# A change to a kernel

A Trainium2 kernel in raw Bass. Each change is traced through the code before it is run; then its result is given, and at the end why.

## The inputs

The reference program's inputs, by name, type and shape:

~~~text
x: float32 [3125, 96]
src: int32 [103125]
dst: int32 [103125]
edge_attr_32: float32 [103125, 32]
L0_gnn_W: float32 [3, 96, 96]
L0_gnn_att_src: float32 [3, 4, 24]
L0_gnn_att_dst: float32 [3, 4, 24]
L0_gnn_bias: float32 [3, 96]
L1_gnn_W1: float32 [96, 96]
L1_gnn_b1: float32 [96]
L1_gnn_W2: float32 [96, 96]
L1_gnn_b2: float32 [96]
L1_gnn_gamma: float32 [96]
L1_gnn_beta: float32 [96]
L1_gnn_eps: float32 [1]
L2_gnn_qW: float32 [96, 96]
L2_gnn_kW: float32 [96, 96]
L2_gnn_vW: float32 [96, 96]
L3_gnn_We: float32 [32, 96]
L3_gnn_be: float32 [96]
L3_gnn_W1: float32 [96, 96]
L3_gnn_b1: float32 [96]
L3_gnn_W2: float32 [96, 96]
L3_gnn_b2: float32 [96]
L3_gnn_gamma: float32 [96]
L3_gnn_beta: float32 [96]
~~~

## The kernel

This version passes the check below. Parts that the changes do not touch are left out, as marked.

~~~python
import math
import concourse.bass as bass
from concourse import mybir
from contextlib import ExitStack, nullcontext
N, D, E, ED, HEADS, LAYERS = 3125, 96, 103125, 32, 4, 3
DH = D // HEADS
P = 128
NT = -(-N // P)
NP = NT * P
NFULL = N // P
NREST = N - NFULL * P
ET = -(-E // P)
EREST = E - (P - 1) * ET
G = 13
# ... lines 15 to 19 left out
VW = 32
# ... lines 21 to 25 left out
TB = 16
GROUP_ROWS = TB * P
SORTED_TILES = -(-(ET + NT) // TB) * TB
SORTED_GROUPS = SORTED_TILES // TB
# ... lines 30 to 32 left out
BANK_BLOCKS = 5
# ... lines 34 to 41 left out
f32, bf16, i32, u16 = mybir.dt.float32, mybir.dt.bfloat16, mybir.dt.int32, mybir.dt.uint16
# ... lines 43 to 48 left out
    def __init__(self, eng, sem, base=0):
        self.eng, self.sem, self.base, self.n = eng, sem, base, 0
# ... lines 51 to 57 left out
def held(eng, turn, sem, value):
    if not isinstance(value, int) or value > 0:
        eng.wait_ge(sem, value)
        eng.sem_inc(turn, 1)
# ... lines 62 to 65 left out
def program(nc, a, out):
    ctx = ExitStack()
    with ctx:
        sb = lambda n, s, d=f32: ctx.enter_context(nc.sbuf_tensor(n, s, d))
# ... lines 70 to 77 left out
        ident = sb("ident", [P, P])
        y = sb("y", [P, NT, D])
        with ExitStack() as c2:
# ... lines 81 to 86 left out
            def project(layer, cur):
                with ExitStack() as c3:
                    xT = c3.enter_context(nc.sbuf_tensor(f"xT{layer}", [D, NP], f32))
                    gat_project(nc, a, layer, cur, ident, xT, hx, wext, arow, att)
                    source_rows(nc, f"sr{layer}", xT, wext, src_row)
# ... lines 92 to 123 left out
def begin(nc, a, x, ident, wext, arow, counts, edges, project):
    ctx = ExitStack()
    with ctx:
        ctx.enter_context(nc.cleanup_on_exit())
        sb = lambda n, s, d=f32: ctx.enter_context(nc.sbuf_tensor("pl" + n, s, d))
        sem = lambda n: nc.alloc_semaphore("st" + n)
# ... lines 130 to 134 left out
        earlier, before, ones = (sb(n, [P, P], bf16) for n in ("earlier", "before", "ones"))
# ... lines 136 to 140 left out
        same = sb("same", [P, G, P], bf16)
# ... lines 142 to 160 left out
        members_made, counted, hist_kept, summed, base_made, base_stored, rank_ready, rank_used, slots_made, stored = (
            sem(n) for n in ("members_made", "counted", "hist_kept", "summed", "base_made", "base_stored", "rank_ready", "rank_used", "slots_made", "stored"))
# ... lines 163 to 167 left out
        with nc.Block() as block:
            @block.sync
            def _(sp):
# ... lines 171 to 175 left out
                for ap, t in ((a["src"], src_i), (a["dst"], dst_i)):
                    for lo, hi in ((0, 112), (112, P - 1)):
                        sp.dma_start(t[lo:hi, :], ap[lo * ET:hi * ET].rearrange("(p t) -> p t", t=ET)).then_inc(loaded, 16)
# ... lines 179 to 198 left out
                sp.dma_start(edges["column"][:, :].rearrange("(p c) o -> p (c o)", p=P), column_i[:]).then_inc(stored, 16)
# ... lines 200 to 203 left out
                sp.wait_ge(rows_cleared, 16 * SORTED_GROUPS)
            @block.gpsimd
            def _(pool):
                nc.gpsimd.memset(ident[:], 0.0).then_inc(const_made, 1)
# ... lines 208 to 218 left out
            def _(dve):
# ... lines 220 to 228 left out
                nc.vector.memset(unused_row[:, :, ED:ED + 1], -1.0).then_inc(row_made, 1)
# ... lines 230 to 238 left out
            def _(pool):
                pool.wait_ge(zeroed, 16 * len(counts) * (ZEROS + 1))
                for t in range(ET):
# ... lines 242 to 246 left out
                    nc.gpsimd.indirect_dma_start(counts[t % 2][:, :], bass.IndirectOffsetOnAxis(ap=cell_slot[:, g % 2, j:j + 1], axis=0),
                                                 cell_add[:, g % 2, j:j + 1], None, compute_op=ALU.add).then_inc(added[t % 2], 16)
# ... lines 249 to 251 left out
            def _(pe):
# ... lines 253 to 268 left out
                def prefix():
# ... lines 270 to 276 left out
                    last.then_inc(summed, 1)
# ... lines 278 to 295 left out
            def _(dve):
# ... lines 297 to 302 left out
                nc.vector.scalar_tensor_tensor(cell[:], cell[:], float(NP), slot_f[:], ALU.mult, ALU.add).then_inc(cells_made, 1)
                dve.wait_ge(cells_made, 1)
                def count(g):
# ... lines 306 to 308 left out
                    nc.vector.tensor_tensor(same[:], rows[:, 0:G * P].rearrange("p (t c) -> p t c", c=P),
                                            key.unsqueeze(2).to_broadcast([P, G, P]), ALU.is_equal).then_inc(rows_free, 1)
# ... lines 311 to 324 left out
                def members():
# ... lines 326 to 332 left out
                    nc.vector.tensor_tensor(member[:], block_f[:].unsqueeze(2).to_broadcast([P, ET, NT]), block_id[:].unsqueeze(1).to_broadcast([P, ET, NT]),
                                            ALU.is_equal).then_inc(members_made, 1)
# ... lines 335 to 340 left out
                def bases():
                    dve.wait_ge(summed, 1)
# ... lines 343 to 351 left out
                    nc.vector.scalar_tensor_tensor(base[:], first_tile[:].unsqueeze(1).to_broadcast([P, T_CHUNKS, NT]), float(P),
                                                   psB[:, 0:T_CHUNKS * NT].rearrange("p (c b) -> p c b", b=NT), ALU.mult, ALU.add).then_inc(base_made, 1)
# ... lines 354 to 370 left out
                for g in range(NG):
# ... lines 372 to 380 left out
                    if g == RANKS_AT + len(pieces):
# ... lines 382 to 386 left out
                        nc.vector.tensor_tensor(block_i[:], block_i[:], part_i[:], ALU.add).then_inc(slots_made, 1)
def transpose_and_project(nc, tag, cur, ident, xT, project=None, outer=None, entry=None):
    ctx = ExitStack()
    with ctx:
        if outer is None:
            ctx.enter_context(nc.cleanup_on_exit())
        sb = lambda n, s, d=f32: ctx.enter_context(nc.sbuf_tensor(tag + n, s, d))
        sem = lambda n: nc.alloc_semaphore(tag + n)
# ... lines 395 to 398 left out
        with (nullcontext(outer) if outer else nc.Block()) as block:
            more = project(ctx, block, sem, sb) if project else None
            @block.tensor
            def _(pe):
# ... lines 403 to 410 left out
                if more:
                    weights, width, ready, keep = more
# ... lines 413 to 422 left out
            def _(act):
                for n, (t, k) in enumerate(groups):
                    act.wait_ge(turned, n + 1)
                    nc.scalar.activation(xT[:, t * P:(t + k) * P], psT[:, n % 2, 0:k * P], ACT.Copy).then_inc(evacuated, 1)
            if more:
                @block.vector
                def _(dve):
                    weights, width, ready, keep = more
# ... lines 431 to 433 left out
                    for n, (t, k) in enumerate(groups):
                        dve.wait_ge(projected, n + 1)
                        keep.group(psH[:, n % 2, 0:k * width].rearrange("p (t w) -> p t w", w=width), t, k).then_inc(kept, 1)
# ... lines 437 to 440 left out
def gat_project(nc, a, layer, cur, ident, xT, hx, wext, arow, att, outer=None, entry=None):
    WE = D + 2 * HEADS
    def project(ctx, block, sem, sb):
        prod = sb("prod", [D, 2, D])
        w_loaded, steps, weights_made = (sem(n) for n in ("w_loaded", "steps", "weights_made"))
        if layer:
            @block.sync
            def _(sp):
                load_gat_weights(sp, a, layer, wext, arow, w_loaded)
        def start(dve):
            if layer:
                dve.wait_ge(w_loaded, 48)
            step = Chain(dve, steps)
            for k in range(2):
                step(nc.vector.tensor_tensor(prod[:, k, :], wext[:, 0:D], arow[:, k, :], ALU.mult))
                nc.vector.reduce_sum(wext[:, D + k * HEADS:D + (k + 1) * HEADS], prod[:, k, :].rearrange("p (h c) -> p h c", c=DH),
                                     axis=AX.X).then_inc(weights_made, 1)
            nc.vector.memset(hx[:, :, :, VC:VW], 0.0)
            step(nc.vector.memset(hx[:, :, :, DH:VC], 1.0))
        def group(ps, t, k):
            for j in range(k):
                nc.vector.tensor_copy(hx[:, t + j, :, 0:DH], ps[:, j, 0:D].rearrange("p (h c) -> p h c", c=DH))
            return nc.vector.tensor_copy(att[:, t:t + k, :], ps[:, :, D:WE])
        return wext[:], WE, lambda pe: pe.wait_ge(weights_made, 2), Keep(start, group)
    return transpose_and_project(nc, f"gp{layer}", cur, ident, xT, project, outer, entry)
def make_tables(nc, a, ident, halves_rows, log_counts, edges):
    ctx = ExitStack()
    with ctx:
        ctx.enter_context(nc.cleanup_on_exit())
        sb = lambda n, s, d=f32: ctx.enter_context(nc.sbuf_tensor("mt" + n, s, d))
        sem = lambda n: nc.alloc_semaphore("mt" + n)
        RING = 3
# ... lines 473 to 478 left out
        loaded = [sem(f"loaded{k}") for k in range(RING)]
        logs_stored = [sem(f"logs_stored{k}") for k in range(OUTS)]
        tiny_made, summed, turned, log_made, logs_made = (sem(n) for n in ("tiny_made", "summed", "turned", "log_made", "logs_made"))
        pieces = [(j, k) for j in range(NB) for k in range(NB)]
        scatter, _ = edge_scatter(nc, ctx, a, edges, "mts", *TABLE_GROUPS)
        with nc.Block() as block:
# ... lines 485 to 489 left out
            def _(sp):
# ... lines 491 to 494 left out
                for n, (j, k) in enumerate(pieces):
                    if n >= RING:
                        sp.wait_ge(summed, n - RING + 1)
                    for w, part in enumerate(halves_rows):
                        sp.dma_start(half[:, n % RING, w], part[k * BW:(k + 1) * BW, j * BW:(j + 1) * BW].rearrange("(t p) c -> p t c", p=P)).then_inc(loaded[n % RING], 16)
# ... lines 500 to 507 left out
            def _(pe):
                for n in range(len(pieces)):
                    pe.wait_ge(summed, n + 1)
# ... lines 511 to 528 left out
            def _(dve):
                nc.vector.memset(tiny[:], TINY).then_inc(tiny_made, 1)
                def add_parts(n):
                    dve.wait_ge(loaded[n % RING], 32 * (n // RING + 1))
                    if n >= OUTS:
                        dve.wait_ge(turned, BT * (n - OUTS + 1))
                    nc.vector.tensor_tensor(cnt[:, n % OUTS], half[:, n % RING, 0], half[:, n % RING, 1], ALU.add).then_inc(summed, 1)
# ... lines 536 to 541 left out
def source_rows(nc, tag, xT, wext, src_row, outer=None, projected=None):
    ctx = ExitStack()
    with ctx:
        if outer is None:
            ctx.enter_context(nc.cleanup_on_exit())
        sem = lambda n: nc.alloc_semaphore(tag + n)
# ... lines 548 to 550 left out
        with (nullcontext(outer) if outer else nc.Block()) as block:
            @block.tensor
            def _(pe):
                if projected:
                    pe.wait_ge(*projected)
                for n, (h, c, m) in enumerate(chunks):
                    if n >= 4:
                        pe.wait_ge(row_kept, n - 3)
                    nc.tensor.matmul(ps[:, n % 4, 0:m], wext[:, D + h:D + h + 1].to_broadcast([D, P]), xT[:, c:c + m], start=True, stop=True).then_inc(row_ready, 1)
            @block.scalar
            def _(act):
                for n, (h, c, m) in enumerate(chunks):
                    act.wait_ge(row_ready, n + 1)
                    nc.scalar.activation(src_row[:, h, c:c + m], ps[:, n % 4, 0:m], ACT.Copy, scale=1.0 - SLOPE).then_inc(row_kept, 1)
    return row_kept, len(chunks)
def edge_scatter(nc, ctx, a, edges, tag, first, last):
    sb = lambda n, s, d=f32: ctx.enter_context(nc.sbuf_tensor(tag + n, s, d))
    sem = lambda n: nc.alloc_semaphore(tag + n)
    STAGES = 2
# ... lines 570 to 572 left out
    feat = sb("feat", [P, STAGES, G, ED])
# ... lines 574 to 577 left out
    def steps(pool):
        pool.dma_start(slot[:], edges["slot"][:, first * G:last * G]).then_inc(tables_loaded, 16)
        pool.dma_start(ends[:], edges["ends"][:, first * G:last * G, :]).then_inc(tables_loaded, 16)
        nc.gpsimd.memset(feat[:], 0.0).then_inc(feat_cleared, 1)
# ... lines 582 to 586 left out
        def load(i):
# ... lines 588 to 591 left out
            pool.dma_start(rows[0:P - 1, :], most[:, g * G * ED:(g + 1) * G * ED]).then_inc(feat_loaded[k], 16)
            n = min(G, EREST - g * G)
            if n > 0:
                pool.dma_start(rows[P - 1:P, 0:n * ED], rest[:, g * G * ED:(g * G + n) * ED]).then_inc(feat_loaded[k], 16)
        load(0)
        pool.wait_ge(tables_loaded, 32)
        for i in range(count):
# ... lines 599 to 604 left out
            nc.gpsimd.tensor_copy(stage[:, k, :, 0:ED], feat[:, k, :, :]).then_inc(staged, 1)
            nc.gpsimd.tensor_copy(stage[:, k, :, ED:RW], ends[:, i * G:(i + 1) * G, :]).then_inc(staged, 1)
# ... lines 607 to 614 left out
def gat_attend(nc, a, layer, ident, hx, att, src_row, log_counts, y, edges):
    ctx = ExitStack()
    tag = f"ga{layer}"
    with ctx:
        ctx.enter_context(nc.cleanup_on_exit())
        sb = lambda n, s, d=f32: ctx.enter_context(nc.sbuf_tensor(tag + n, s, d))
        sem = lambda n: nc.alloc_semaphore(tag + n)
# ... lines 622 to 626 left out
        RUN_TILES = (9, 8, 8)
        RUN_FIRST = (0, 9, 17)
        RW_MAX = RUN_TILES[0] * P
        FOUR = P // VW
# ... lines 631 to 641 left out
        CHUNKS = len(RUN_TILES)
# ... lines 643 to 716 left out
        with nc.Block() as block:
            @block.sync
            def _(sp):
                sp.dma_start(bias[:], bcast_rows(a["L0_gnn_bias"][layer], P)).then_inc(bias_loaded, 16)
                for _, _, load in loads:
# ... lines 722 to 725 left out
                    else:
# ... lines 727 to 729 left out
                        row, first, width = (block_first[j] + q) * P, RUN_FIRST[c] * P, RUN_TILES[c] * P
                        sp.dma_start(mask[:, k, 0:width], log_counts[row:row + P, first:first + width]).then_inc(mask_loaded[k], 16)
            @block.gpsimd
            def _(pool):
                scattering = scatter(pool)
                def add_masks(r):
                    j, c, h = runs[r]
                    first, width = RUN_FIRST[c] * P, RUN_TILES[c] * P
                    for i, q in enumerate(added_tiles(j)):
                        row = (block_first[j] + q) * P
                        pool.wait_ge(clamped, add_count[r] + i + 1)
                        pool.dma_start(logit[:, r % L_BUFS, q, 0:width], log_counts[row:row + P, first:first + width], accum_op=ALU.add).then_inc(mask_added[r % L_BUFS], 16)
# ... lines 742 to 753 left out
            def _(dve):
                nc.vector.reduce_sum(fold[:], ident[:].rearrange("p (e c) -> p c e", c=VW), axis=AX.X).then_inc(fold_made, 1)
                nc.vector.tensor_scalar(src_fifth[:], att[:, :, 0:HEADS], SLOPE, None, ALU.mult)
                nc.vector.tensor_scalar(least[:], att[:, :, HEADS:2 * HEADS], -(1.0 - SLOPE), None, ALU.mult)
                nc.vector.tensor_scalar(dst_less[:], att[:, :, HEADS:2 * HEADS], -1.0 / (1.0 - SLOPE), None, ALU.add).then_inc(setup, 1)
                dve.wait_ge(setup, 1)
                def maximum(n):
# ... lines 761 to 766 left out
                    nc.vector.tensor_tensor_reduce(out=unused[:], in0=near[:, f, :], in1=src_row[:, h, f * HALF:(f + 1) * HALF], scale=1.0, scalar=LOWEST,
                                                   op0=ALU.add, op1=ALU.max, accum_out=top[:, q, h, f:f + 1]).then_inc(max_done, 1)
                def columns(j):
# ... lines 770 to 774 left out
                    step(nc.vector.scalar_tensor_tensor(col[:, 0, 0:nt, :], col[:, 0, 0:nt, :], 1.0 / (1.0 - SLOPE), dst_less[:, tiles, :], ALU.mult, ALU.add))
                    step(nc.vector.scalar_tensor_tensor(col[:, 1, 0:nt, :], col[:, 0, 0:nt, :], SLOPE, col[:, 0, 0:nt, :], ALU.mult, ALU.max))
                    step(nc.vector.tensor_tensor(dst_bias[:, j % 2, 0:nt, :], att[:, tiles, HEADS:2 * HEADS], col[:, 1, 0:nt, :], ALU.subtract))
                    step(nc.vector.tensor_tensor(low_bias[:, j % 2, 0:nt, :], dst_bias[:, j % 2, 0:nt, :], least[:, tiles, :], ALU.add))
                def clamp(r, q):
# ... lines 780 to 783 left out
                    nc.vector.tensor_scalar(logit[:, r % L_BUFS, q, 0:width], src_row[:, h, first:first + width], dst_bias[:, j % 2, q, h:h + 1],
                                            low_bias[:, j % 2, q, h:h + 1], ALU.add, ALU.max).then_inc(clamped, 1)
                def finish_logit(r, q):
# ... lines 787 to 790 left out
                    nc.vector.scalar_tensor_tensor(part, src_row[:, h, first:first + width], least[:, block_first[j] + q, h:h + 1], part, ALU.max, ALU.add).then_inc(logit_ready, 1)
                def output(j):
# ... lines 793 to 796 left out
                    step(nc.vector.tensor_scalar(rden[:, 0:nt, :], psT[:, 0:nt, :, DH], 1e-16, None, ALU.add))
                    step(nc.vector.reciprocal(rden[:, 0:nt, :], rden[:, 0:nt, :]))
                    step(nc.vector.tensor_tensor(yb.rearrange("p q (h c) -> p q h c", h=HEADS), psT[:, 0:nt, :, 0:DH],
                                                 rden[:, 0:nt, :].unsqueeze(3).to_broadcast([P, nt, HEADS, DH]), ALU.mult))
                    step(nc.vector.tensor_tensor(yb, yb, bias[:].unsqueeze(1).to_broadcast([P, nt, D]), ALU.add))
# ... lines 802 to 833 left out
            def _(act):
# ... lines 835 to 844 left out
                def keep_output(r):
# ... lines 846 to 849 left out
                    nc.scalar.activation(o_sb[:, h, 0:width], psO[:, h, 0:width], ACT.Copy).then_inc(o_kept, 1)
# ... lines 851 to 853 left out
                for u, (r, t) in enumerate(units):
                    j, c, h = runs[r]
                    if r + AHEAD < len(runs):
                        for at, q in zip(BIAS_AT, kept_tiles(runs[r + AHEAD][0])):
                            if t == at:
# ... lines 859 to 864 left out
                    if t == LAG + 1 and r and runs[r - 1][1] == CHUNKS - 1:
# ... lines 866 to 868 left out
            def _(pe):
# ... lines 870 to 877 left out
                def values(v):
# ... lines 879 to 886 left out
                    for w in range(v - t % FOUR, v + 1):
                        s = units[w][1]
                        row = (s % FOUR) * VW
                        last = nc.tensor.matmul(psO[row:row + VW, h, 0:width], hx[:, tile(r, s), h, :], prob[:, w % P_BUFS, 0:width],
                                                start=(c == 0 and s < FOUR), stop=(c == CHUNKS - 1 and s + FOUR >= RUN_TILES[c]),
                                                skip_group_check=True, tile_position=(0, row))
                    last.then_inc(prob_used, 1 + t % FOUR)
                for u in range(len(units) + LAG):
                    if u < len(units):
# ... lines 896 to 902 left out
                        for q in range(BLOCK_TILES[j]):
                            last = nc.tensor.transpose(psE[:, u % E_BUFS, q * P:(q + 1) * P], logit[:, r % L_BUFS, q, t * P:(t + 1) * P], ident[:])
# ... lines 905 to 910 left out
def layer_norm(nc, tag, x, y):
    ctx = ExitStack()
    with ctx:
        ctx.enter_context(nc.cleanup_on_exit())
        sb = lambda n, s, d=f32: ctx.enter_context(nc.sbuf_tensor(tag + n, s, d))
        sem = lambda n: nc.alloc_semaphore(tag + n)
        mean, var = sb("mean", [P, NT]), sb("var", [P, NT])
        steps, var_ready, std_ready = (sem(n) for n in ("steps", "var_ready", "std_ready"))
        with nc.Block() as block:
            @block.vector
            def _(dve):
                step = Chain(dve, steps)
                over = lambda t: t[:].unsqueeze(2).to_broadcast([P, NT, D])
                step(nc.vector.tensor_tensor(x[:], x[:], y[:], ALU.add))
# ... lines 925 to 929 left out
                nc.vector.tensor_scalar(var[:], var[:], 1.0 / D, LN_EPS, ALU.mult, ALU.add).then_inc(var_ready, 1)
# ... lines 931 to 937 left out
def gin_pool(nc, a, x, xT, halves_rows):
    ctx = ExitStack()
    with ctx:
        ctx.enter_context(nc.cleanup_on_exit())
        sb = lambda n, s, d=f32: ctx.enter_context(nc.sbuf_tensor("gin" + n, s, d))
        sem = lambda n: nc.alloc_semaphore("gin" + n)
        RING = 3
        half = sb("half", [P, RING, 2, BT, BW], u16)
        cnt = sb("cnt", [P, RING, BT, BW])
        eps = sb("eps", [D, 1])
        ps = ctx.enter_context(nc.psum_tensor("ginps", [D, 2, 2, 512], f32))
        loaded = [sem(f"loaded{k}") for k in range(RING)]
        eps_loaded, eps_made, summed, used, kept = (sem(n) for n in ("eps_loaded", "eps_made", "summed", "used", "kept"))
        pieces = [(j, k) for j in range(NB) for k in range(NB)]
        with nc.Block() as block:
            @block.sync
            def _(sp):
                sp.dma_start(eps[:], bcast_rows(a["L1_gnn_eps"], D)).then_inc(eps_loaded, 16)
                for n, (j, k) in enumerate(pieces):
                    if n >= RING:
                        sp.wait_ge(summed, n - RING + 1)
                    for w, part in enumerate(halves_rows):
                        sp.dma_start(half[:, n % RING, w], part[k * BW:(k + 1) * BW, j * BW:(j + 1) * BW].rearrange("(t p) c -> p t c", p=P)).then_inc(loaded[n % RING], 16)
            @block.tensor
            def _(pe):
                for n, (j, k) in enumerate(pieces):
                    if k == 0 and j >= 2:
                        pe.wait_ge(kept, j - 1)
                    pe.wait_ge(summed, n + 1)
                    for t in range(BT):
                        s = k * BT + t
                        for f in range(2):
                            last = nc.tensor.matmul(ps[:, j % 2, f, 0:HW], x[:, s, :], cnt[:, n % RING, t, f * HW:(f + 1) * HW], start=(s == 0), stop=(s == NT - 1))
                    last.then_inc(used, 1)
            @block.vector
            def _(dve):
                def add_parts(n):
                    dve.wait_ge(loaded[n % RING], 32 * (n // RING + 1))
                    if n >= RING:
                        dve.wait_ge(used, n - RING + 1)
                    nc.vector.tensor_tensor(cnt[:, n % RING], half[:, n % RING, 0], half[:, n % RING, 1], ALU.add).then_inc(summed, 1)
                def keep(j):
                    dve.wait_ge(used, NB * (j + 1))
                    block_T = xT[:, j * BW:(j + 1) * BW].rearrange("p (f c) -> p f c", f=2)
                    nc.vector.scalar_tensor_tensor(block_T, block_T, eps[:, 0:1], ps[:, j % 2, :, 0:HW], ALU.mult, ALU.add).then_inc(kept, 1)
                dve.wait_ge(eps_loaded, 16)
                nc.vector.tensor_scalar(eps[:], eps[:], 1.0, None, ALU.add).then_inc(eps_made, 1)
                dve.wait_ge(eps_made, 1)
                for n, (j, k) in enumerate(pieces):
                    add_parts(n)
                    if k == 2 and j:
                        keep(j - 1)
                keep(NB - 1)
def mlp_norm(nc, a, layer, ident, xT, y):
    ctx = ExitStack()
    with ctx:
        ctx.enter_context(nc.cleanup_on_exit())
        sb = lambda n, s, d=f32: ctx.enter_context(nc.sbuf_tensor(layer + n, s, d))
        sem = lambda n: nc.alloc_semaphore(layer + n)
# ... lines 997 to 1000 left out
        ps = [ctx.enter_context(nc.psum_tensor(f"{layer}ps{k}", [D, 2, 512], f32)) for k in range(2)]
        psY = ctx.enter_context(nc.psum_tensor(layer + "psY", [P, 2, 512], f32))
# ... lines 1003 to 1008 left out
        with nc.Block() as block:
            @block.sync
            def _(sp):
                for k in range(2):
                    sp.dma_start(w[:, k, :], a[f"{layer}_W{k + 1}"]).then_inc(loaded, 16)
                for k, name in enumerate(("b1", "b2", "gamma", "beta")):
                    sp.dma_start(vec[:, k:k + 1], a[f"{layer}_{name}"].unsqueeze(1)).then_inc(loaded, 16)
            @block.tensor
            def _(pe):
                pe.wait_ge(loaded, 96)
                for k, src in ((0, xT), (1, z1)):
                    for n, (c, m) in enumerate(chunks):
# ... lines 1021 to 1024 left out
                        nc.tensor.matmul(ps[k][:, n % 2, 0:m], w[:, k, :], src[:, c:c + m], start=True, stop=True).then_inc(multiplied[k], 1)
                pe.wait_ge(normed, 1)
                for n, (t, k) in enumerate(groups):
                    if n >= 2:
                        pe.wait_ge(kept, n - 1)
                    for j in range(k):
                        last = nc.tensor.transpose(psY[:, n % 2, j * D:(j + 1) * D], z1[:, (t + j) * P:(t + j + 1) * P], ident[0:D, 0:D])
                    last.then_inc(turned, 1)
            @block.scalar
            def _(act):
                act.wait_ge(loaded, 96)
                for k, dst, func in ((0, z1, ACT.Relu), (1, z2, ACT.Identity)):
# ... lines 1037 to 1042 left out
                nc.scalar.activation(z1[:], z2[:], ACT.Relu, bias=vec[:, 3:4], scale=stat[:, 3:4]).then_inc(normed, 1)
            @block.vector
            def _(dve):
# ... lines 1046 to 1052 left out
                nc.vector.tensor_scalar(stat[:, 1:2], stat[:, 1:2], 1.0 / N, BN_EPS, ALU.mult, ALU.add).then_inc(var_ready, 1)
# ... lines 1054 to 1059 left out
def value_project(nc, a, x, ident, xT, hx):
    def project(ctx, block, sem, sb):
        wv = sb("wv", [D, D])
        w_loaded, steps = sem("w_loaded"), sem("steps")
        @block.sync
        def _(sp):
            sp.dma_start(wv[:], a["L2_gnn_vW"]).then_inc(w_loaded, 16)
        def start(dve):
            nc.vector.memset(hx[:, :, :, DH + 1:VW], 0.0).then_inc(steps, 1)
            dve.wait_ge(steps, 1)
            nc.vector.memset(hx[:, :, :, DH:DH + 1], 1.0)
        def group(ps, t, k):
            for j in range(k):
                last = nc.vector.tensor_copy(hx[:, t + j, :, 0:DH], ps[:, j, :].rearrange("p (h c) -> p h c", c=DH))
            return last
        return wv[:], D, lambda pe: pe.wait_ge(w_loaded, 16), Keep(start, group)
    transpose_and_project(nc, "vp", x, ident, xT, project)
def project_heads(nc, a, xT, heads_T):
    ctx = ExitStack()
    with ctx:
        ctx.enter_context(nc.cleanup_on_exit())
        sb = lambda n, s, d=f32: ctx.enter_context(nc.sbuf_tensor("ph" + n, s, d))
        sem = lambda n: nc.alloc_semaphore("ph" + n)
        weights = sb("weights", [D, 2, HEADS, VW])
        ps = ctx.enter_context(nc.psum_tensor("phps", [P, 4, 512], f32))
        w_cleared, w_loaded, projected, kept_k, kept_q = (sem(n) for n in ("w_cleared", "w_loaded", "projected", "kept_k", "kept_q"))
        jobs = [(w, c, min(512, NP - c)) for c in range(0, NP, 512) for w in range(2)]
        with nc.Block() as block:
# ... lines 1088 to 1100 left out
            def _(act):
                for n, (w, c, m) in enumerate(jobs):
                    if w == 0:
                        act.wait_ge(projected, n + 1)
                        nc.scalar.activation(heads_T["k"][:, c:c + m], ps[:, n % 4, 0:m], ACT.Copy).then_inc(kept_k, 1)
# ... lines 1106 to 1112 left out
def dot_attend(nc, a, x, ident, xT, hx, log_counts, y, edges):
    value_project(nc, a, x, ident, xT, hx)
    ctx = ExitStack()
    with ctx:
        sb = lambda n, s, d=f32: ctx.enter_context(nc.sbuf_tensor("dot" + n, s, d))
# ... lines 1118 to 1120 left out
        sem = lambda n: nc.alloc_semaphore("dot" + n)
        RING = 3
# ... lines 1123 to 1125 left out
        logs = sb("logs", [P, RING, BT, BW])
# ... lines 1127 to 1131 left out
        psS = ctx.enter_context(nc.psum_tensor("dotpsS", [P, S_BUFS, 2, 512], f32))
        psO = ctx.enter_context(nc.psum_tensor("dotpsO", [P, 2, 512], f32))
        logs_loaded = [sem(f"logs_loaded{k}") for k in range(RING)]
# ... lines 1135 to 1145 left out
        place = {turn: n for n, turn in enumerate(turns_of)}
        score_count = {}
        for turn in turns_of:
            if turn[0] == "score":
                score_count[turn] = len(score_count) + 1
# ... lines 1151 to 1158 left out
        scatter, _ = edge_scatter(nc, ctx, a, edges, "dots", *DOT_GROUPS)
        with nc.Block() as block:
# ... lines 1161 to 1165 left out
            def _(sp):
                for j in range(NB):
                    for k in range(BT):
                        n = j * BT + k
                        if n >= RING:
                            sp.wait_ge(cnt_made, (n - RING + 1) * BT)
                        sp.dma_start(logs[:, n % RING, :, :],
                                     log_counts[k * BW:(k + 1) * BW, j * BW:(j + 1) * BW].rearrange("(t p) c -> p t c", p=P)
                                     ).then_inc(logs_loaded[n % RING], 16)
            @block.tensor
            def _(pe):
                def scores(t):
                    j, s = divmod(t, NT)
# ... lines 1179 to 1188 left out
                def values(t):
                    s = t % NT
                    pe.wait_ge(prob_ready, 2 * (t + 1))
                    for f in range(2):
                        for h in range(HEADS):
                            last = nc.tensor.matmul(psO[h * VW:(h + 1) * VW, f, 0:HW], hx[:, s, h, :], work[:, t % W_BUFS, h, f * HW:(f + 1) * HW],
                                                    start=(s == 0), stop=(s == NT - 1), skip_group_check=True, tile_position=(0, h * VW))
                    last.then_inc(prob_used, 1)
                def turn_output(j):
# ... lines 1198 to 1200 left out
                    for q in range(BT):
                        last = nc.tensor.transpose(flat(n)[:, q * P:(q + 1) * P], o_sb[:, q * P:(q + 1) * P], ident[:])
# ... lines 1203 to 1212 left out
            def _(act):
                def keep_output(j):
                    act.wait_ge(prob_used, (j + 1) * NT)
                    nc.scalar.activation(o_sb[:].rearrange("p (f c) -> p f c", f=2), psO[:, :, 0:HW], ACT.Copy).then_inc(o_kept, 1)
                act.wait_ge(one_made, 1)
                for t in range(TILES):
                    n = t // BT
                    act.wait_ge(logs_loaded[n % RING], 16 * (n // RING + 1))
                    if t >= C_BUFS:
                        act.wait_ge(prob_ready, 2 * (t - C_BUFS + 1))
                    nc.scalar.activation(cnt[:, t % C_BUFS, :], logs[:, n % RING, t % BT, :], ACT.Exp, bias=less_one[:, 0:1]).then_inc(cnt_made, 1)
# ... lines 1224 to 1234 left out
            def _(dve):
                def output(j):
                    dve.wait_ge(o_turned, j + 1)
                    step = Chain(dve, out_steps, j * OUT)
                    o = flat(place["output", j]).rearrange("p (q h c) -> p q h c", h=HEADS, c=VW)
                    yb = y[:, j * BT:(j + 1) * BT, :]
                    step(nc.vector.tensor_scalar(rden[:], o[:, :, :, DH], 1e-8, None, ALU.add))
                    step(nc.vector.reciprocal(rden[:], rden[:]))
                    for h in range(HEADS):
                        last = nc.vector.tensor_tensor(yb[:, :, h * DH:(h + 1) * DH], o[:, :, h, 0:DH],
                                                       rden[:, :, h:h + 1].to_broadcast([P, BT, DH]), ALU.mult)
                    step(last)
                    step(nc.vector.tensor_tensor(yb, yb, x[:, j * BT:(j + 1) * BT, :], ALU.add))
                nc.vector.memset(less_one[:], -1.0).then_inc(one_made, 1)
                for t in range(TILES):
                    dve.wait_ge(cnt_made, t + 1)
                    for f in range(2):
                        part = 2 * t + f
                        cols = slice(f * HW, (f + 1) * HW)
                        dve.wait_ge(exp_ready, 2 * part + 2)
                        w = work[:, t % W_BUFS, :, cols]
                        nc.vector.tensor_scalar(w, w, EXP_LOW, EXP_HIGH, ALU.max, ALU.min).then_inc(clipped, 1)
                        dve.wait_ge(clipped, part + 1)
                        nc.vector.tensor_tensor(w, w, cnt[:, t % C_BUFS, cols].unsqueeze(1).to_broadcast([P, HEADS, HW]), ALU.mult).then_inc(prob_ready, 1)
                    if t >= NT and t % NT == OUT_AFTER:
                        output(t // NT - 1)
                output(NB - 1)
def edge_messages(nc, a, x, y, xtab, ident, edges):
    ctx = ExitStack()
    with ctx:
# ... lines 1265 to 1271 stand in the diff
        BANKS = NT // BANK_BLOCKS
        xe = sb("xe", [P, NT, D])
        be = sb("be", [P, D])
        we = sb("we", [P, CT, D])
        zero = sb("zero", [P, 512], bf16)
        local_id = sb("local_id", [P, P])
# ... lines 1278 to 1296 stand in the diff
        with nc.Block() as block:
            @block.sync
            def _(sp):
                sp.dma_start(be[:], bcast_rows(a["L3_gnn_be"], P)).then_inc(be_loaded, 16)
                sp.dma_start(column[:], edges["column"][0:SORTED_TILES, :].rearrange("t o -> o t")).then_inc(column_loaded, 16)
                sp.wait_ge(we_cleared, 1)
                for k in range(CT):
                    sp.dma_start(we[k * ED:(k + 1) * ED, k, :], a["L3_gnn_We"]).then_inc(we_loaded, 16)
                for g in range(SORTED_GROUPS):
                    if g >= ROWS:
                        sp.wait_ge(src_ready, g - ROWS + 1)
                        sp.wait_ge(same_ready, (g - ROWS + 1) * NCH)
                        sp.wait_ge(feat_packed, g - ROWS + 1)
                    sp.dma_start(row[:, g % ROWS, :, :].rearrange("p k w -> p (k w)"), sorted_groups[g]).then_inc(row_loaded[g % ROWS], 16)
            @block.gpsimd
            def _(pool):
# ... lines 1313 to 1323 stand in the diff
            @block.scalar
            def _(act):
                act.wait_ge(xe_made, 1)
                act.dma_start(xtab[:, :].rearrange("(t p) d -> p t d", p=P), xe[:]).then_inc(x_stored, 16)
# ... lines 1328 to 1348 stand in the diff
                nc.vector.memset(we[:], 0.0).then_inc(we_cleared, 1)
                dve.wait_ge(be_loaded, 16)
# ... lines 1351 to 1376 stand in the diff
                    nc.vector.tensor_tensor(y[:, lo:lo + BANK_BLOCKS, :].rearrange("p t d -> p (t d)"), ps_a[:, k, 0:BANK_BLOCKS * D],
                                            x[:, lo:lo + BANK_BLOCKS, :].rearrange("p t d -> p (t d)"), ALU.add)
            @block.tensor
            def _(pe):
                pe.wait_ge(zero_made, 1)
                for k in range(BANKS):
# ... lines 1383 to 1412 stand in the diff
        def _(sp):
            sp.dma_start(out[0:NFULL * P, :].rearrange("(t p) d -> p t d", p=P), x[:, 0:NFULL, :]).then_inc(stored, 16)
            sp.dma_start(out[NFULL * P:N, :], x[0:NREST, NFULL, :]).then_inc(stored, 16)
            sp.wait_ge(stored, 32)
_INS = ['x', 'src', 'dst', 'edge_attr_32', 'L0_gnn_W', 'L0_gnn_att_src', 'L0_gnn_att_dst', 'L0_gnn_bias',
        'L1_gnn_W1', 'L1_gnn_b1', 'L1_gnn_W2', 'L1_gnn_b2', 'L1_gnn_gamma', 'L1_gnn_beta', 'L1_gnn_eps',
        'L2_gnn_qW', 'L2_gnn_kW', 'L2_gnn_vW', 'L3_gnn_We', 'L3_gnn_be', 'L3_gnn_W1', 'L3_gnn_b1',
        'L3_gnn_W2', 'L3_gnn_b2', 'L3_gnn_gamma', 'L3_gnn_beta']
def kernel(**inputs):
    import numpy as _np
    import concourse.bacc as _bacc
    from concourse import mybir as _mybir
    from concourse.bass_utils import run_bass_kernel_spmd as _run
    nc = _bacc.Bacc("TRN2", target_bir_lowering=False, num_devices=1)
    arrays, args = {}, {}
    for name in _INS:
        a = _np.ascontiguousarray(inputs[name])
        arrays[f"in_{name}_dram"] = a
        args[name] = nc.dram_tensor(f"in_{name}_dram", a.shape, _mybir.dt.from_np(a.dtype), kind="ExternalInput").ap()
    out = nc.dram_tensor("out_dram", (N, D), _mybir.dt.float32, kind="ExternalOutput").ap()
    program(nc, args, out)
    r = _run(nc, [arrays], core_ids=[0])
    return r.results[0]["out_dram"]
~~~

## The check

Each version is built for the chip and then run in the instruction-level simulator with its race detector on. The run must end, and the outputs must be finite and agree with the reference within bounds. A version can fail by a data race, a semaphore race, a deadlock, NaN or inf, wrong values, a read of memory that it has not written, or a refusal by the build. The simulator fills memory that was never written with NaN and refuses most reads of bytes that still belong to an earlier tile.

## Change 1, to the kernel above

~~~diff
--- before.py
+++ after.py
@@ -1265,7 +1265,9 @@
         ctx.enter_context(nc.cleanup_on_exit())
         sb = lambda n, s, d=f32: ctx.enter_context(nc.sbuf_tensor("em" + n, s, d))
         sem = lambda n: nc.alloc_semaphore("em" + n)
-        ROWS = 3
+        ROWS = 6
+        XG = 4
+        RING = 4
         CT = 4
         NCH = TB // CT
         CHUNKS = SORTED_GROUPS * NCH
@@ -1278,19 +1280,19 @@
         column = sb("column", [1, SORTED_TILES], i32)
         row = sb("row", [P, ROWS, TB, RW])
         feat = sb("feat", [P, 2, TB, ED])
-        src = sb("src", [P, 2, TB], i32)
-        featT = sb("featT", [P, 2, P])
-        xg = sb("xg", [P, 2, TB, D])
-        msg = sb("msg", [P, 2, CT, D])
-        same = sb("same", [P, 2, CT, P])
-        ps_f = ctx.enter_context(nc.psum_tensor("emps_f", [P, 512], f32))
+        src = sb("src", [P, XG, TB], i32)
+        featT = sb("featT", [P, 2, NCH, P])
+        xg = sb("xg", [P, XG, TB, D])
+        msg = sb("msg", [P, RING, CT, D])
+        same = sb("same", [P, RING, CT, P])
+        ps_f = ctx.enter_context(nc.psum_tensor("emps_f", [P, NCH, P], f32))
         ps_m = ctx.enter_context(nc.psum_tensor("emps_m", [P, 2, 512], f32))
         ps_a = ctx.enter_context(nc.psum_tensor("emps_a", [P, BANKS, 512], f32))
         flat_a = ps_a[:, :, :].rearrange("p k c -> p (k c)")
         be_loaded, xe_made, x_stored, we_cleared, we_loaded, column_loaded, zero_made, id_made = (
             sem(n) for n in ("be_loaded", "xe_made", "x_stored", "we_cleared", "we_loaded", "column_loaded", "zero_made", "id_made"))
         row_loaded = [sem(f"row_loaded{k}") for k in range(ROWS)]
-        gathered = [[sem(f"gathered{h}_{c}") for c in range(NCH)] for h in range(2)]
+        gathered = [[sem(f"gathered{h}_{c}") for c in range(NCH)] for h in range(XG)]
         src_ready, feat_packed, feat_turned, feat_kept, pre_ready, raw_ready, msg_ready, same_ready, summed = (
             sem(n) for n in ("src_ready", "feat_packed", "feat_turned", "feat_kept", "pre_ready", "raw_ready", "msg_ready", "same_ready", "summed"))
         sorted_groups = edges["sorted"][:, :].rearrange("(g p k) w -> g p (k w)", p=P, k=TB)
@@ -1313,11 +1315,11 @@
                 nc.gpsimd.iota(local_id[:], pattern=[[1, P]], base=0, channel_multiplier=0, allow_small_or_imprecise_dtypes=True).then_inc(id_made, 1)
                 pool.wait_ge(x_stored, 16)
                 for g in range(SORTED_GROUPS):
-                    h = g % 2
+                    h = g % XG
                     pool.wait_ge(src_ready, g + 1)
                     for c in range(NCH):
-                        if g >= 2:
-                            pool.wait_ge(raw_ready, (g - 2) * NCH + c + 1)
+                        if g >= XG:
+                            pool.wait_ge(raw_ready, (g - XG) * NCH + c + 1)
                         for t in range(c * CT, (c + 1) * CT):
                             nc.gpsimd.indirect_dma_start(xg[:, h, t, :], None, xtab[:, :],
                                                          bass.IndirectOffsetOnAxis(ap=src[:, h, t:t + 1], axis=0)).then_inc(gathered[h][c], 16)
@@ -1328,21 +1330,24 @@
                 def pack(g):
                     act.wait_ge(row_loaded[g % ROWS], 16 * (g // ROWS + 1))
                     if g >= 2:
-                        act.wait_ge(feat_turned, (g - 1) * NCH)
+                        act.wait_ge(feat_turned, g - 1)
                     nc.scalar.activation(feat[:, g % 2, :, :], row[:, g % ROWS, :, 0:ED], ACT.Copy).then_inc(feat_packed, 1)
+                def keep(g):
+                    act.wait_ge(feat_turned, g + 1)
+                    if g >= 2:
+                        act.wait_ge(pre_ready, (g - 1) * NCH)
+                    nc.scalar.activation(featT[:, g % 2, :, :], ps_f[:], ACT.Copy).then_inc(feat_kept, 1)
                 pack(0)
-                for v in range(CHUNKS + 1):
+                pack(1)
+                keep(0)
+                for v in range(CHUNKS):
                     g, c = divmod(v, NCH)
                     if c == 1 and g + 1 < SORTED_GROUPS:
-                        pack(g + 1)
-                    if v < CHUNKS:
-                        act.wait_ge(feat_turned, v + 1)
-                        if v >= 2:
-                            act.wait_ge(pre_ready, v - 1)
-                        nc.scalar.activation(featT[:, v % 2, :], ps_f[:, 0:P], ACT.Copy).then_inc(feat_kept, 1)
-                    if v:
-                        act.wait_ge(raw_ready, v)
-                        nc.scalar.activation(msg[:, (v - 1) % 2, :, :], msg[:, (v - 1) % 2, :, :], ACT.Relu).then_inc(msg_ready, 1)
+                        keep(g + 1)
+                    if c == 2 and g + 2 < SORTED_GROUPS:
+                        pack(g + 2)
+                    act.wait_ge(raw_ready, v + 1)
+                    nc.scalar.activation(msg[:, v % RING, :, :], msg[:, v % RING, :, :], ACT.Relu).then_inc(msg_ready, 1)
             @block.vector
             def _(dve):
                 nc.vector.memset(zero[:], 0.0).then_inc(zero_made, 1)
@@ -1351,26 +1356,33 @@
                 nc.vector.tensor_tensor(xe[:], x[:], be[:].unsqueeze(1).to_broadcast([P, NT, D]), ALU.add).then_inc(xe_made, 1)
                 def sources(g):
                     dve.wait_ge(row_loaded[g % ROWS], 16 * (g // ROWS + 1))
-                    if g >= 2:
+                    if g >= XG:
                         for c in range(NCH):
-                            dve.wait_ge(gathered[g % 2][c], 16 * CT * (g // 2))
-                    nc.vector.tensor_copy(src[:, g % 2, :], row[:, g % ROWS, :, ED + 1]).then_inc(src_ready, 1)
-                sources(0)
-                sources(1)
+                            dve.wait_ge(gathered[g % XG][c], 16 * CT * (g // XG))
+                    nc.vector.tensor_copy(src[:, g % XG, :], row[:, g % ROWS, :, ED + 1]).then_inc(src_ready, 1)
+                def one_hot(v):
+                    g, c = divmod(v, NCH)
+                    lo = c * CT
+                    if v >= RING:
+                        dve.wait_ge(summed, v - RING + 1)
+                    nc.vector.tensor_tensor(same[:, v % RING, :, :], local_id[:].unsqueeze(1).to_broadcast([P, CT, P]),
+                                            row[:, g % ROWS, lo:lo + CT, ED:ED + 1].to_broadcast([P, CT, P]), ALU.is_equal).then_inc(same_ready, 1)
+                for g in range(XG):
+                    sources(g)
                 dve.wait_ge(id_made, 1)
+                one_hot(0)
+                one_hot(1)
                 for v in range(CHUNKS):
                     g, c = divmod(v, NCH)
                     lo = c * CT
-                    if v >= 2:
-                        dve.wait_ge(summed, v - 1)
-                    nc.vector.tensor_tensor(same[:, v % 2, :, :], local_id[:].unsqueeze(1).to_broadcast([P, CT, P]),
-                                            row[:, g % ROWS, lo:lo + CT, ED:ED + 1].to_broadcast([P, CT, P]), ALU.is_equal).then_inc(same_ready, 1)
                     dve.wait_ge(pre_ready, v + 1)
-                    dve.wait_ge(gathered[g % 2][c], 16 * CT * (g // 2 + 1))
-                    nc.vector.tensor_tensor(msg[:, v % 2, :, :].rearrange("p t d -> p (t d)"), ps_m[:, v % 2, 0:CT * D],
-                                            xg[:, g % 2, lo:lo + CT, :].rearrange("p t d -> p (t d)"), ALU.add).then_inc(raw_ready, 1)
-                    if c == NCH - 1 and g + 2 < SORTED_GROUPS:
-                        sources(g + 2)
+                    dve.wait_ge(gathered[g % XG][c], 16 * CT * (g // XG + 1))
+                    nc.vector.tensor_tensor(msg[:, v % RING, :, :].rearrange("p t d -> p (t d)"), ps_m[:, v % 2, 0:CT * D],
+                                            xg[:, g % XG, lo:lo + CT, :].rearrange("p t d -> p (t d)"), ALU.add).then_inc(raw_ready, 1)
+                    if c == NCH - 1 and g + XG < SORTED_GROUPS:
+                        sources(g + XG)
+                    if v + 2 < CHUNKS:
+                        one_hot(v + 2)
                 dve.wait_ge(summed, CHUNKS)
                 for k in range(BANKS):
                     lo = k * BANK_BLOCKS
@@ -1383,30 +1395,42 @@
                     nc.tensor.matmul(ps_a[:, k, :], zero[:, 0:P], zero[:], start=True, stop=False, skip_group_check=True)
                 pe.wait_ge(column_loaded, 16)
                 pe.wait_ge(we_loaded, 16 * CT)
-                at = pe.alloc_register("at")
-                for v in range(CHUNKS + 1):
-                    if v < CHUNKS:
-                        g, c = divmod(v, NCH)
-                        if c == 0:
-                            pe.wait_ge(feat_packed, g + 1)
-                        if v:
-                            pe.wait_ge(feat_kept, v)
-                        nc.tensor.transpose(ps_f[:, 0:P], feat[:, g % 2, c * CT:(c + 1) * CT, :].rearrange("p t k -> p (t k)"), ident[:]).then_inc(feat_turned, 1)
-                        pe.wait_ge(feat_kept, v + 1)
-                        if v >= 2:
-                            pe.wait_ge(raw_ready, v - 1)
-                        nc.tensor.matmul(ps_m[:, v % 2, 0:CT * D], featT[:, v % 2, :], we[:].rearrange("p t d -> p (t d)"),
-                                         start=True, stop=True).then_inc(pre_ready, 1)
-                    if v:
-                        w = v - 1
-                        pe.wait_ge(same_ready, w + 1)
-                        pe.wait_ge(msg_ready, w + 1)
-                        for t in range(CT):
-                            pe.reg_load(at, column[0:1, w * CT + t:w * CT + t + 1])
-                            lo = pe.snap(at, min_val=0, max_val=(BANKS - 1) * 512 + (BANK_BLOCKS - 1) * D)
-                            last = nc.tensor.matmul(flat_a[:, bass.ds(lo, D)], same[:, w % 2, t, :], msg[:, w % 2, t, :],
-                                                    start=False, stop=(w == CHUNKS - 1 and t == CT - 1), skip_group_check=True)
-                        last.then_inc(summed, 1)
+                at = [pe.alloc_register(f"at{t}") for t in range(TB)]
+                def turn(g):
+                    pe.wait_ge(feat_packed, g + 1)
+                    if g:
+                        pe.wait_ge(feat_kept, g)
+                    for c in range(NCH):
+                        last = nc.tensor.transpose(ps_f[:, c, :], feat[:, g % 2, c * CT:(c + 1) * CT, :].rearrange("p t k -> p (t k)"), ident[:])
+                    last.then_inc(feat_turned, 1)
+                def project(v):
+                    g, c = divmod(v, NCH)
+                    if c == 0:
+                        pe.wait_ge(feat_kept, g + 1)
+                    if v >= 2:
+                        pe.wait_ge(raw_ready, v - 1)
+                    nc.tensor.matmul(ps_m[:, v % 2, 0:CT * D], featT[:, g % 2, c, :], we[:].rearrange("p t d -> p (t d)"),
+                                     start=True, stop=True).then_inc(pre_ready, 1)
+                def add_up(v):
+                    g, c = divmod(v, NCH)
+                    if c == 0:
+                        pe.reg_load(at, column[0:1, g * TB:(g + 1) * TB])
+                    pe.wait_ge(same_ready, v + 1)
+                    pe.wait_ge(msg_ready, v + 1)
+                    for t in range(CT):
+                        lo = pe.snap(at[c * CT + t], min_val=0, max_val=(BANKS - 1) * 512 + (BANK_BLOCKS - 1) * D)
+                        last = nc.tensor.matmul(flat_a[:, bass.ds(lo, D)], same[:, v % RING, t, :], msg[:, v % RING, t, :],
+                                                start=False, stop=(v == CHUNKS - 1 and t == CT - 1), skip_group_check=True)
+                    last.then_inc(summed, 1)
+                turn(0)
+                project(0)
+                for v in range(CHUNKS):
+                    g, c = divmod(v, NCH)
+                    if c == 0 and g + 1 < SORTED_GROUPS:
+                        turn(g + 1)
+                    if v + 1 < CHUNKS:
+                        project(v + 1)
+                    add_up(v)
 def store(nc, x, out):
     with nc.semaphore("stored") as stored, nc.Block() as block:
         @block.sync
~~~

### Trace

1. The hunks in order.
- Constants: ROWS 3→6, new XG=4 and RING=4.
- Buffers: `src` and `xg` get XG slots, `featT` becomes [P, 2, NCH, P], and `msg` and `same` get RING slots. `ps_f` becomes [P, NCH, P], and `gathered` becomes XG lists.
- Pool: gather slots go modulo XG, with a `raw_ready` wait shifted by XG.
- Scalar engine: `pack` waits in group units, a new `keep(g)` evacuates a whole group, and the Relu is no longer one chunk behind.
- Vector engine: `one_hot` is split out and runs two chunks ahead, and `sources` runs XG groups ahead.
- Tensor engine: `turn`, `project` and `add_up` replace the single loop. There are sixteen registers, loaded by one `reg_load` per group.

2. Sizes. ET = 806 and NT = 25, so 831 rounds up to SORTED_TILES = 832 and SORTED_GROUPS = 52. NCH = 4, CHUNKS = 208, BANKS = 5. `ps_f` is 4·128·4 = 2048 bytes, exactly one bank. With two for `ps_m` and five for `ps_a`, that makes eight banks, as before. The four transposes each write 128 columns inside that bank.
SBUF growth per partition: `xg` 12288, `same` 4096, `msg` 3072, `featT` 3072, `src` 128, and `row` about 6.5 KiB with RW near 34. That is about 29 KiB, giving a phase of about 75 KiB beside x, y and ident. The full list of live tensors is left out, but the visible ones are far from 208 KiB.

3. Are row slots reused safely? Load g ≥ 6 waits `src_ready` g−5, `same_ready` (g−5)·4 and `feat_packed` g−5. For g = 6 that is 1, 4 and 1: sources(0), one_hot(0..3) and pack(0), which are all the readers of row slot 0. For g = 51 it is 46, 184 and 46, covering group 45, slot 3 = 51 % 6. `one_hot` itself has no `row_loaded` wait. Its group is at most g+1, and sources(g+1) waited for that row earlier on the same queue. The load is therefore ordered before it, and the two `row_loaded` waiters (pack and sources) both finish before the next increment on that semaphore.

4. Do `src` and `xg` turn over safely? sources(4) waits for each `gathered[0][c]` at 16·4·1 = 64, so every gather reading `src` slot 0 has landed. Gather g = 4, c waits `raw_ready` c+1, so the add that read `xg` slot 0 chunk c is done. The add for g waits 64·(g//4+1): 64 for groups 0–3 and 832 for group 51. Could the gathers of g+4 feed that wait early? They start only after `raw_ready` 4g+c+1, which follows the wait. That leaves no mixing of rounds.

5. Feature path. pack(g) writes feat[g%2] after `feat_turned` g−1, meaning turn(g−2) completed. Only the last of the four transposes increments; the Trainium skill's TensorE page says matmuls start and complete in program order, so that one covers the others. turn(g) waits `feat_packed` g+1 and `feat_kept` g, so ps_f was read out by keep(g−1). keep(g) waits `feat_turned` g+1 and, from g = 2, `pre_ready` (g−1)·4: projections through 4(g−1)−1, the last user of featT[g%2]. project(4g) waits `feat_kept` g+1. PE writes and ScalarE reads of the ps_f bank therefore alternate under semaphores, with no bank collision.

6. `ps_m`: project(v) waits `raw_ready` v−1, so the add of chunk v−2 has read that bank. The add of v waits `pre_ready` v+1. While project(v+1) writes the other bank, the add reads bank v%2; the banks differ.

7. `msg` lost its direct `summed` wait. Does the add of chunk v overwrite a slot that add_up(v−4) still reads? The last one_hot before it on the vector queue is one_hot(v+1), issued at trip v−1, which waits `summed` v−2 when v+1 ≥ 4. At v = 4, one_hot(5) waited `summed` 2, so add_up(0) and add_up(1) are done; slot 0 needs only add_up(0). At v = 100 it is 98, covering 0..97, where 96 is needed. At v = 207 no new one_hot is issued at 206; one_hot(207) at trip 205 waited 204, covering 0..203, and 203 is the one needed. The slot is free, and that `summed` wait has nothing to spare there. `same`: one_hot(v) waits `summed` v−3, covering add_up(v−4) exactly.

8. Deadlock, first trips. Vector: sources(0..3) need only the first loads, then one_hot(0), one_hot(1). Scalar: `xe` store, pack(0), pack(1), keep(0). PE: turn(0), project(0) after keep(0). PE v=0: turn(1) needs `feat_packed` 2 and `feat_kept` 1, both given; project(1); add_up(0) needs `same_ready` 1 and `msg_ready` 1. Vector v=0 adds after `pre_ready` 1, and Scalar v=0 relus. Scalar v=1: keep(1) needs `feat_turned` 2, already issued by PE. Scalar v=2: pack(2) needs `feat_turned` 1. PE v=3: project(4) needs `feat_kept` 2, from Scalar v=1. PE v=4: turn(2) needs `feat_packed` 3 (Scalar v=2) and `feat_kept` 2.

9. Middle and last trips. PE v=4g: turn(g+1) needs pack(g+1), at Scalar 4g−2, and keep(g), at 4g−3. Those precede relu(4g−1), which add_up(4g−1) already needed. Scalar 4g+1: keep(g+1) needs turn(g+1) and `pre_ready` 4g, both behind PE work not waiting for relu(4g+1). Vector v: one_hot(v+2) needs `summed` v−1, thus add_up(v−2), thus relu(v−2), thus the add of v−2, already done; before it PE needs project(v−1), which needs `raw_ready` v−2. Vector 4g+3: sources(g+4) needs row g+4, which needs `same_ready` (g−1)·4 and `feat_packed` g−1; both are past. At the end, turn and keep stop at group 51 and pack at 51; project stops at 207. `summed` reaches 208 for the final read.

10. Registers. `pe.reg_load(at, column[0:1, g * TB:(g + 1) * TB])` fills sixteen registers from sixteen int32 words; g = 51 reads 816..832, inside `column`. It runs at c == 0 in add_up, while earlier add_ups used `at` in program order on the same queue. A fresh `snap` is taken at each use, so no stale value is kept across a rewrite. Tile t of chunk c uses at[c·4+t], equal to column v·4+t as before. Whether the loader takes a list, and how many registers the engine has, the Trainium skill does not say; this is the remaining build risk.

11. Gather depth. Up to 64 indirect DMAs may be outstanding rather than 32. The Trainium skill's hang page names too many descriptors on the Pool queue as a cause, but nothing printed shows a limit crossed by these small gathers.

12. Values. featT[:, g%2, c, :] is the transpose of chunk c, and `we` is unchanged; the sums are the same in the same order. The riskiest access is the `msg` write without its own `summed` wait, closed by `dve.wait_ge(summed, v - RING + 1)` inside the preceding one_hot. No fault was found; the list form of `reg_load` is the residue. The forecast is a pass.

Verdict before the run: it passes the check (chance of passing: 86 in 100).

### Result

The version passed the check. It also gave the right result on a Trainium2 chip.

## Why change 1 passed

A near version failed with a data race:

~~~text
PsumBankConflict: PSUM bank conflict (core 0): Activation READ(emps_f) and the earlier PE WRITE(emps_f) both use PSUM bank 0, partitions 0-31, and nothing orders them: the earlier instruction is PE instruction #14226 and engine Activation is only synchronized with PE instructions through #14225.
Prior Instruction I-50143 :  PE Matmult out=[dt.float32@emps_f_set+128:[[512, 128], [1, 128]]] in=[dt.float32@ident_set:[[128, 128], [1, 128]], dt.float32@emfeat_set+128:[[1024, 128], [1, 128]]] start_tensor_calc=True stop_tensor_calc=True is_transpose=True tile_size=(128, 128) tile_position=(0, 0)  update:S[emfeat_turned]++1
[cut]
~~~

From that version to this one (the hunks that bear on the fault; one other is left out):

~~~diff
--- before.py
+++ after.py
@@ -1331,21 +1331,20 @@
                     act.wait_ge(row_loaded[g % ROWS], 16 * (g // ROWS + 1))
                     if g >= 2:
-                        act.wait_ge(feat_turned, (g - 1) * NCH)
+                        act.wait_ge(feat_turned, g - 1)
                     nc.scalar.activation(feat[:, g % 2, :, :], row[:, g % ROWS, :, 0:ED], ACT.Copy).then_inc(feat_packed, 1)
-                def keep(v):
-                    act.wait_ge(feat_turned, v + 1)
-                    if v >= RING:
-                        act.wait_ge(pre_ready, v - RING + 1)
-                    nc.scalar.activation(featT[:, v % RING, :], ps_f[:, v % RING, :], ACT.Copy).then_inc(feat_kept, 1)
+                def keep(g):
+                    act.wait_ge(feat_turned, g + 1)
+                    if g >= 2:
+                        act.wait_ge(pre_ready, (g - 1) * NCH)
+                    nc.scalar.activation(featT[:, g % 2, :, :], ps_f[:], ACT.Copy).then_inc(feat_kept, 1)
                 pack(0)
                 pack(1)
                 keep(0)
-                keep(1)
                 for v in range(CHUNKS):
                     g, c = divmod(v, NCH)
-                    if c == 1 and 1 <= g and g + 1 < SORTED_GROUPS:
-                        pack(g + 1)
-                    if v + 2 < CHUNKS:
-                        keep(v + 2)
+                    if c == 1 and g + 1 < SORTED_GROUPS:
+                        keep(g + 1)
+                    if c == 2 and g + 2 < SORTED_GROUPS:
+                        pack(g + 2)
                     act.wait_ge(raw_ready, v + 1)
                     nc.scalar.activation(msg[:, v % RING, :, :], msg[:, v % RING, :, :], ACT.Relu).then_inc(msg_ready, 1)
@@ -1398,16 +1397,18 @@
                 pe.wait_ge(we_loaded, 16 * CT)
                 at = [pe.alloc_register(f"at{t}") for t in range(TB)]
-                def turn(v):
+                def turn(g):
+                    pe.wait_ge(feat_packed, g + 1)
+                    if g:
+                        pe.wait_ge(feat_kept, g)
+                    for c in range(NCH):
+                        last = nc.tensor.transpose(ps_f[:, c, :], feat[:, g % 2, c * CT:(c + 1) * CT, :].rearrange("p t k -> p (t k)"), ident[:])
+                    last.then_inc(feat_turned, 1)
+                def project(v):
                     g, c = divmod(v, NCH)
                     if c == 0:
-                        pe.wait_ge(feat_packed, g + 1)
-                    if v >= RING:
-                        pe.wait_ge(feat_kept, v - RING + 1)
-                    nc.tensor.transpose(ps_f[:, v % RING, :], feat[:, g % 2, c * CT:(c + 1) * CT, :].rearrange("p t k -> p (t k)"), ident[:]).then_inc(feat_turned, 1)
-                def project(v):
-                    pe.wait_ge(feat_kept, v + 1)
+                        pe.wait_ge(feat_kept, g + 1)
                     if v >= 2:
                         pe.wait_ge(raw_ready, v - 1)
-                    nc.tensor.matmul(ps_m[:, v % 2, 0:CT * D], featT[:, v % RING, :], we[:].rearrange("p t d -> p (t d)"),
+                    nc.tensor.matmul(ps_m[:, v % 2, 0:CT * D], featT[:, g % 2, c, :], we[:].rearrange("p t d -> p (t d)"),
                                      start=True, stop=True).then_inc(pre_ready, 1)
                 def add_up(v):
@@ -1423,9 +1424,9 @@
                     last.then_inc(summed, 1)
                 turn(0)
-                turn(1)
                 project(0)
                 for v in range(CHUNKS):
-                    if v + 2 < CHUNKS:
-                        turn(v + 2)
+                    g, c = divmod(v, NCH)
+                    if c == 0 and g + 1 < SORTED_GROUPS:
+                        turn(g + 1)
                     if v + 1 < CHUNKS:
                         project(v + 1)
~~~

The place most likely to break is `ps_f`. Its [P, NCH, P] fp32 shape is 4·128·4 = 2048 bytes, one bank, which PE writes and Activation reads. The rule comes from the skill's PSUM page and the message alike: two engines on one bank and quadrant need an order; the page adds that this holds even at disjoint columns.

Here the order alternates by whole group. `keep(g)` waits `act.wait_ge(feat_turned, g + 1)`, and `last.then_inc(feat_turned, 1)` sits on the fourth transpose. The TensorE page says matmuls complete in program order, so all four are done. `turn(g)` then waits `pe.wait_ge(feat_kept, g)`, so the previous read is over.

The near version split the same bank into four slots, and the wait in its `turn` ordered only reuse of one slot: `if v >= RING: pe.wait_ge(feat_kept, v - RING + 1)`. It issued `turn(0)` and `turn(1)` together, while `keep(0)` waited only for `feat_turned` 1. The message's writer, `emps_f_set+128` from `emfeat_set+128`, fits `turn(1)`; the reader is not printed and is likely `keep(0)`. Activation being synchronized only through #14225, with the write at #14226, fits that. The kernel before the change was safe because `pe.wait_ge(feat_kept, v)` let one transpose at a time into the bank.

This version also ran right on the chip; no chip run of the near version is shown.

The trace in hindsight. The forecast was right. Step 5 decided it: it ordered PE writes and ScalarE reads of the `ps_f` bank in both directions, and step 2 had shown that `ps_f` fills one bank. Step 7's tight `msg` case holds on recount: `one_hot(207)` waits `summed` 204, covering chunk 203. The passing build and chip run settle step 10's doubts over a list given to `reg_load` and sixteen registers. They also show step 11's 64 gathers, against 32 before, do no harm in this run. Step 2's SBUF total rested partly on left-out allocations.

To carry over. When a PSUM tile is split into slots or its writes are batched, check whether the slots share a bank and quadrant, and that each read by another engine waits for every write already issued to that bank and quadrant, not only to its own slot, and that each later write to the same bank and quadrant waits for that read.
